# A change to a kernel

A Trainium2 kernel in Tile for eight cores. Each change is traced through the code before it is run; then its result is given, and at the end why.

## The inputs

From the reference program:

~~~python
kernel_name = 'mk_flamingo_gated_d1_seqx_r8_43b7f8'
~~~

The reference program's inputs, by name, type and shape, before any split over the cores:

~~~text
x: bfloat16 [32, 100, 128]
ctx_512: bfloat16 [32, 1444, 64]
g_xattn: bfloat16 [1]
g_ffn: bfloat16 [1]
L0_xattn_Wq: bfloat16 [128, 128]
L0_xattn_Wkv: bfloat16 [256, 64]
L0_xattn_Wo: bfloat16 [128, 128]
L0_ffn_wqkv: bfloat16 [24, 128]
L0_ffn_w1: bfloat16 [8, 704, 128]
L0_ffn_w2: bfloat16 [8, 128, 352]
~~~

## The kernel

This version passes the check below.

~~~python
import contextlib
import concourse.bass as bass
import concourse.tile as tile
from concourse import mybir
from concourse.masks import make_identity
DT = mybir.dt
AF = mybir.ActivationFunctionType
ALU = mybir.AluOpType
AX = mybir.AxisListType
ET = mybir.EngineType
BF, F16, F32, F32R, I32 = DT.bfloat16, DT.float16, DT.float32, DT.float32r, DT.int32
NB, NQ, NK, D, L = 4, 100, 1444, 128, 64
NH, HD = 16, 8
E, F = 8, 352
SHIFT = 8.0
SCALE = HD ** -0.5
CORES = ("core_a", "core_b", "hbm")
KMAP = {}
for _s in range(6):
    for _p in range(2):
        KMAP[2 * _s + _p] = (_s if _p == 0 else 4 + _s) if _s < 4 else (8 + (_s - 4) if _p == 0 else 10 + (_s - 4))
def input_shard_spec():
    return {"x": (CORES, None, None), "ctx_512": (CORES, None, None)}
def kernel(tc, ins, outs):
    nc = tc.nc
    out = outs[0]
    x, ctx = ins["x"], ins["ctx_512"]
    V, G, A, T = nc.vector, nc.gpsimd, nc.scalar, nc.tensor
    with (
        tc.sbuf_pool(name="const", bufs=1) as cp,
        tc.sbuf_pool(name="work", bufs=2) as wp,
        tc.sbuf_pool(name="pbuf", bufs=4) as pb,
        tc.tile_pool(name="dram", bufs=1, space=bass.MemoryType.DRAM) as dp,
        contextlib.ExitStack() as stack,
        tc.manual_schedule(engines={ET.PE, ET.Activation, ET.DVE, ET.Pool, ET.SP}),
    ):
        pools = {}
        def ring(dtype=F32):
            return pools["m"].tile([128, 2, 512 if dtype == F32 else 1024], dtype, name="sc", tag="sc", bufs=3)
        def misc_tile(dtype=F32):
            return pools["m"].tile([128, 512 if dtype == F32 else 1024], dtype, name="misc", tag="misc", bufs=1)
        x_sb = cp.tile([NQ, NB, D], BF, name="x_sb")
        zz = cp.tile([128, NB, 12, L], BF, name="zz")
        wq_sb = cp.tile([128, D], BF, name="wq_sb")
        wk_sb = cp.tile([128, 2, L], BF, name="wk_sb")
        wo_sb = cp.tile([128, D], BF, name="wo_sb")
        wg_sb = cp.tile([24, D], BF, name="wg_sb")
        w1T = cp.tile([128, 2, E * F], BF, name="w1T")
        w2_sb = cp.tile([128, E, F], BF, name="w2_sb")
        g2 = cp.tile([128, 2], BF, name="g2")
        wrm = cp.tile([128, 512], BF, name="wrm")
        V.memset(wrm[:], 0.0)
        G.memset(zz[:, :, 11, :], 0.0)
        nc.sync.dma_start(out=x_sb[:, 0, :], in_=x[0, :, :])
        nc.sync.dma_start(out=zz[:, 0, 0:11, :], in_=ctx[0, 0:1408, :].rearrange("(p c) l -> p c l", p=128))
        nc.sync.dma_start(out=wk_sb[:], in_=ins["L0_xattn_Wkv"][:, :].rearrange("(a p) l -> p a l", a=2))
        nc.sync.dma_start(out=wq_sb[:], in_=ins["L0_xattn_Wq"][:, :])
        for par in range(2):
            nc.sync.dma_start(out=zz[64 * par : 64 * par + 36, par::2, 11, :], in_=ctx[par::2, 1408:1444, :].rearrange("b p l -> p b l"))
        nc.sync.dma_start(out=x_sb[:, 1:4, :], in_=x[1:4, :, :].rearrange("b t d -> t b d"))
        nc.sync.dma_start(out=zz[:, 1:4, 0:11, :], in_=ctx[1:4, 0:1408, :].rearrange("b (p c) l -> p b c l", p=128))
        nc.sync.dma_start(out=wo_sb[:], in_=ins["L0_xattn_Wo"][:, :])
        nc.sync.dma_start(out=wg_sb[:], in_=ins["L0_ffn_wqkv"][:, :])
        nc.sync.dma_start(out=g2[:, 0:1], in_=ins["g_xattn"][:].partition_broadcast(128))
        nc.sync.dma_start(out=g2[:, 1:2], in_=ins["g_ffn"][:].partition_broadcast(128))
        nc.sync.dma_start(out=w2_sb[:], in_=ins["L0_ffn_w2"][:, :, :].rearrange("e h f -> h e f"))
        w1d = dp.tile([2, E * F, D], BF, name="w1d")
        for a in range(2):
            nc.sync.dma_start(out=w1d[a].rearrange("(e f) h -> e f h", e=E), in_=ins["L0_ffn_w1"][:, a * F : (a + 1) * F, :])
        for a in range(2):
            nc.sync.dma_start_transpose(w1T[:, a : a + 1, :], w1d[a])
        idf = cp.tile([128, 128], F32, name="idf")
        idb = cp.tile([128, 128], BF, name="idb")
        hmask = cp.tile([128, 4], F32, name="hmask")
        nshift = cp.tile([128, 1], F32, name="nshift")
        nhalf = cp.tile([128, 4], F32, name="nhalf")
        tri = cp.tile([128, 8, 8], F32, name="tri")
        th = cp.tile([128, 2], F32, name="th")
        V.memset(nshift[:], 1.0)
        A.activation(th[:, 0:1], nshift[:], AF.Sqrt)
        make_identity(nc, idf[:])
        V.tensor_copy(idb[:], idf[:])
        V.tensor_reduce(hmask[:], idf[:].rearrange("p (g j d) -> p j g d", g=4, j=4), axis=AX.XY, op=ALU.add)
        V.memset(nhalf[:], -0.5)
        st = cp.tile([NQ, NB, 6], F32, name="st")
        mv = cp.tile([NQ, NB, 2], F32, name="mv")
        ve = cp.tile([NQ, NB], F32, name="ve")
        rs = cp.tile([NQ, NB], F32, name="rs")
        xn = cp.tile([NQ, NB, D], F32, name="xn")
        def rsqrt(dst, v, var, w):
            G.tensor_scalar(v, var, 1e-5, None, op0=ALU.add)
            G.tensor_tensor(dst, v, nhalf[0:NQ, 0:w], op=ALU.pow)
        def ln1_stats(b0, b1):
            for b in range(b0, b1):
                V.bn_stats(st[:, b, :], x_sb[:, b, :])
            for b in range(b0, b1):
                V.bn_aggr(mv[:, b, :], st[:, b, :])
            if b0 == 0:
                A.activation(ve[:, 0:1], mv[:, 0, 1:2], AF.Sqrt, bias=1e-5)
                A.activation(th[:, 0:1], nshift[:], AF.Exp)
                V.reciprocal(rs[:, 0:1], ve[:, 0:1])
            else:
                rsqrt(rs[:, b0:b1], ve[:, b0:b1], mv[:, b0:b1, 1], b1 - b0)
        def ln1_norm(b0, b1):
            for b in range(b0, b1):
                V.tensor_scalar(xn[:, b, :], x_sb[:, b, :], mv[:, b, 0:1], rs[:, b : b + 1], op0=ALU.subtract, op1=ALU.mult)
        def ln1(b0, b1):
            ln1_stats(b0, b1)
            ln1_norm(b0, b1)
        wqT = cp.tile([128, 128], F32, name="wqT")
        woT = cp.tile([128, 128], F32, name="woT")
        wgT = cp.tile([128, 24], F32, name="wgT")
        wkT = cp.tile([128, 128], BF, name="wkT")
        wvT = cp.tile([128, 128], BF, name="wvT")
        kt = [cp.tile([128, 12, 128], F32R, name=f"kt{b}") for b in range(NB)]
        zt = [cp.tile([128, 6, 128], BF, name=f"zt{b}") for b in range(NB)]
        vp = [cp.tile([128, 2, 6, 4, 40], F16, name=f"vp{b}") for b in range(NB)]
        for b in range(NB):
            G.memset(vp[b][:, :, :, :, 16:24], 1.0)
        xnT = cp.tile([128, NB * NQ], F32, name="xnT")
        qm = cp.tile([128, NB, 4, NQ], F32R, name="qm")
        H = (slice(0, 64), slice(64, 128))
        def zt_mm(b, m, s0=0, s1=6):
            for s in range(s0, s1):
                T.transpose(m[:, s * 128 : (s + 1) * 128], zz[:, b, 2 * s : 2 * s + 2, :].rearrange("p a l -> p (a l)"), idb[:])
        def zt_cp(b, m, E2, s0=0, s1=6):
            E2(zt[b][:, s0:s1, :].rearrange("p s k -> p (s k)"), m[:, s0 * 128 : s1 * 128])
        def k_mm(b, s0, s1, banks, o=0):
            for par in range(2):
                T.matmul(banks[par][:, o : o + 128 * (s1 - s0)], wkT[H[par], :], zt[b][H[par], s0:s1, :], start=True, stop=True)
        def v_mm(b, s0, s1, banks, o=0):
            for s in range(s0, s1):
                for par in range(2):
                    T.matmul(banks[par][:, o + 128 * (s - s0) : o + 128 * (s - s0 + 1)], zt[b][H[par], s, :], wvT[H[par], :], start=True, stop=True)
        def k_cp(b, s0, s1, src, E2, par=None):
            n = s1 - s0
            k0 = 0 if s0 == 0 else 8
            if par is None:
                E2(kt[b][:, k0 : k0 + 2 * n, :].rearrange("p (a c) k -> p a (c k)", a=2), src)
            else:
                E2(kt[b][:, k0 + par * n : k0 + (par + 1) * n, :].rearrange("p c k -> p (c k)"), src)
        def v_cp(b, s0, s1, src, E2):
            for lo, d in ((0, 0), (16, 24)):
                E2(
                    vp[b][:, :, s0:s1, :, d : d + 16].rearrange("p a s g m -> p a (s g) m"),
                    src.rearrange("p a (x m) -> p a x m", m=32)[:, :, :, lo : lo + 16],
                )
        def kv_mm(b, i):
            if i == 0:
                t = ring(BF)
                zt_mm(b, t[:, 0, :])
                return t
            t = ring()
            bk = (t[:, 0, :], t[:, 1, :])
            if i == 1:
                k_mm(b, 0, 4, bk)
            elif i == 2:
                k_mm(b, 4, 6, bk)
                v_mm(b, 4, 6, bk, 256)
            else:
                v_mm(b, 0, 4, bk)
            return t
        def kv_cp(b, i, t):
            c = V.tensor_copy
            if i == 0:
                zt_cp(b, t[:, 0, :], c)
            elif i == 1:
                k_cp(b, 0, 4, t[:], c)
            elif i == 2:
                k_cp(b, 4, 6, t[:, :, 0:256], c)
                v_cp(b, 4, 6, t[:, :, 256:512], c)
            else:
                v_cp(b, 0, 4, t[:], c)
        def s_mm(b, c, h):
            ps = ring()
            for gg in range(2):
                g = 2 * h + gg
                r = slice(32 * g, 32 * g + 32)
                if c < 11:
                    T.matmul(ps[:, gg, 0:400], kt[b][r, KMAP[c], :], qm[r, b, :, :].rearrange("p j q -> p (j q)"), start=True, stop=True)
                else:
                    for par in range(2):
                        T.matmul(ps[H[par], gg, 0:400], kt[b + par][r, KMAP[11], H[par]], qm[r, b + par, :, :].rearrange("p j q -> p (j q)"), start=True, stop=True)
            return ps
        def s_act(p, h, ps):
            A.activation(p[:, 2 * h : 2 * h + 2, :], ps[:, :, 0:400], AF.Exp, bias=-SHIFT, scale=SCALE)
        def av(os, b, c, p, first, last):
            r0, r1 = (0, 128) if c < 11 else (64 * (b % 2), 64 * (b % 2) + 36)
            for w, (lo, hi, c0) in enumerate(((0, 300, 0), (300, 400, 8))):
                for g in range(4):
                    T.matmul(os[32 * g : 32 * g + 32, lo:hi], vp[b][r0:r1, c % 2, c // 2, g, c0 : c0 + 32], p[r0:r1, g, lo:hi], start=first and w == 0, stop=last, skip_group_check=True)
        w2T = cp.tile([128, 22, 128], BF, name="w2T")
        def small_weights():
            A.activation(th[:], g2[:], AF.Tanh)
            V.tensor_scalar(th[:, 1:2], th[:, 1:2], 0.5, None, op0=ALU.mult)
            mt = misc_tile(BF)
            T.transpose(mt[:, 0:128], wo_sb[:], idb[:])
            T.transpose(mt[:, 128:152], wg_sb[:], idb[0:24, 0:24])
            V.tensor_scalar(woT[:], mt[:, 0:128], th[:, 0:1], None, op0=ALU.mult)
            V.tensor_copy(wgT[:], mt[:, 128:152])
            G.memset(tri[:], 1.0)
            G.affine_select(out=tri[:], in_=tri[:], pattern=[[1, 8], [-1, 8]], compare_op=ALU.is_gt, fill=0.0, base=0, channel_multiplier=0)
            yield
        def w2_steps():
            for n0 in range(0, 22, 5):
                n1 = min(n0 + 5, 22)
                mt = misc_tile(BF)
                for c in range(n0, n1):
                    T.transpose(mt[:, 128 * (c - n0) : 128 * (c - n0) + 128], w2_sb[:].rearrange("p e f -> p (e f)")[:, c::22], idb[:])
                V.tensor_copy(w2T[:, n0:n1, :].rearrange("p c h -> p (c h)"), mt[:, 0 : (n1 - n0) * 128])
                yield
        x1s = cp.tile([NQ, NB, D], F32, name="x1s")
        xn2b = cp.tile([128, NB, NQ], BF, name="xn2b")
        gateB = cp.tile([128, NB, NQ], BF, name="gateB")
        res = [cp.tile([128, 2 if i == 0 else 1, D], BF, name=f"res{i}") for i in range(3)]
        for r in res:
            G.memset(r[96:128, :, :], 0.0)
        every = [cp.tile([128, 8, 2 if i == 0 else 1, D], BF, name=f"every{i}") for i in range(3)]
        RES = {0: (0, 0), 1: (0, 1), 2: (1, 0), 3: (2, 0)}
        def post(os, b, tail):
            osb = wp.tile([128, 400], F32, name="osb")
            if tail:
                A.copy(osb[:, 0:200], os[:, 0:200])
                V.tensor_copy(osb[:, 200:400], os[:, 200:400])
            else:
                V.tensor_copy(osb[:], os[:, 0:400])
            yield
            ot = misc_tile()
            for j in range(4):
                T.transpose(ot[0:NQ, 128 * j : 128 * j + 128], osb[:, NQ * j : NQ * j + NQ], idf[:])
            otv = ot[0:NQ, :].rearrange("p (j g r) -> p j g r", j=4, g=4)
            r = wp.tile([NQ, 4, 4], F32, name="rcp")
            V.reciprocal(r[:, 0:3, :], otv[:, 0:3, :, 16])
            V.reciprocal(r[:, 3, :], otv[:, 3, :, 8])
            on = wp.tile([NQ, 4, 4, 8], F32, name="on")
            for j in range(4):
                o0 = (0, 8, 24, 24)[j]
                V.tensor_tensor(on[:, :, j, :], otv[:, j, :, o0 : o0 + 8], r[:, j, :].unsqueeze(2).to_broadcast([NQ, 4, 8]), op=ALU.mult)
            yield
            mt = misc_tile()
            T.transpose(mt[:, 0:NQ], on[:].rearrange("p g j d -> p (g j d)"), idf[0:NQ, 0:NQ])
            onT = wp.tile([128, NQ], F32, name="onT")
            V.tensor_copy(onT[:], mt[:, 0:NQ])
            yield
            ma = misc_tile()
            T.matmul(ma[0:NQ, 0:128], onT[:], woT[:], start=True, stop=True)
            x1 = x1s[:, b, :]
            V.tensor_tensor(x1, ma[0:NQ, 0:128], x_sb[:, b, :], op=ALU.add)
            st2 = wp.tile([NQ, 6], F32, name="st2")
            mv2 = wp.tile([NQ, 2], F32, name="mv2")
            rs2 = wp.tile([NQ, 1], F32, name="rs2")
            ve2 = wp.tile([NQ, 1], F32, name="ve2")
            V.bn_stats(st2[:], x1)
            V.bn_aggr(mv2[:], st2[:])
            rsqrt(rs2[:], ve2[:], mv2[:, 1:2], 1)
            yield
            xn2 = wp.tile([NQ, D], F32, name="xn2")
            V.tensor_scalar(xn2[:], x1, mv2[:, 0:1], rs2[:], op0=ALU.subtract, op1=ALU.mult)
            yield
            mx = misc_tile()
            T.transpose(mx[:, 0:NQ], xn2[:], idf[0:NQ, 0:NQ])
            xn2T = wp.tile([128, NQ], F32, name="xn2T")
            V.tensor_copy(xn2T[:], mx[:, 0:NQ])
            if tail:
                A.copy(xn2b[:, b, :], mx[:, 0:NQ])
            else:
                G.tensor_copy(xn2b[:, b, :], xn2T[:])
            yield
            mg = misc_tile()
            T.matmul(mg[0:NQ, 0:24], xn2T[:], wgT[:], start=True, stop=True)
            qkv = wp.tile([NQ, 24], F32, name="qkv")
            V.tensor_copy(qkv[:], mg[0:NQ, 0:24])
            S3 = [NQ, 8, 8]
            pr = wp.tile(S3, F32, name="g_pr")
            mx8 = wp.tile([NQ, 8], F32, name="g_mx")
            V.tensor_tensor(pr[:], qkv[:, 0:8].unsqueeze(2).to_broadcast(S3), qkv[:, 8:16].unsqueeze(1).to_broadcast(S3), op=ALU.mult)
            V.tensor_reduce(mx8[:], pr[:], axis=AX.X, op=ALU.max)
            V.tensor_tensor(pr[:], pr[:], mx8[:].unsqueeze(2).to_broadcast(S3), op=ALU.subtract)
            yield
            ex = wp.tile([NQ, 2, 8, 8], F32, name="g_ex")
            nd = wp.tile([NQ, 2, 8], F32, name="g_nd")
            rd = wp.tile([NQ, 8], F32, name="g_rd")
            lg = wp.tile([NQ, 8], F32, name="g_lg")
            A.activation(ex[:, 0, :, :], pr[:], AF.Exp)
            V.tensor_tensor(ex[:, 1, :, :], ex[:, 0, :, :], qkv[:, 16:24].unsqueeze(1).to_broadcast(S3), op=ALU.mult)
            V.tensor_reduce(nd[:], ex[:], axis=AX.X, op=ALU.add)
            V.reciprocal(rd[:], nd[:, 0, :])
            V.tensor_tensor(lg[:], nd[:, 1, :], rd[:], op=ALU.mult)
            m1 = wp.tile([NQ, 1], F32, name="g_m1")
            V.tensor_reduce(m1[:], lg[:], axis=AX.X, op=ALU.max, negate=True)
            yield
            el = wp.tile([NQ, 8], F32, name="g_el")
            A.activation(el[:], lg[:], AF.Exp, bias=m1[:])
            gab = wp.tile([NQ, 8, 2, 8], F32, name="g_ab")
            num = wp.tile([NQ, 8], F32, name="g_num")
            other = lg[:].unsqueeze(1).to_broadcast(S3)
            own = lg[:].unsqueeze(2).to_broadcast(S3)
            V.tensor_tensor(gab[:, :, 0, :], other, own, op=ALU.is_gt)
            V.tensor_tensor(gab[:, :, 1, :], other, own, op=ALU.is_equal)
            V.tensor_tensor(gab[:, :, 1, :], gab[:, :, 1, :], tri[0:NQ], op=ALU.mult)
            V.tensor_reduce(num[:], gab[:], axis=AX.XY, op=ALU.add)
            yield
            gs = wp.tile([NQ, 1], F32, name="g_s")
            gt = wp.tile([NQ, 8], F32, name="g_t")
            V.scalar_tensor_tensor(gt[:], num[:], 2.0, el[:], op0=ALU.is_lt, op1=ALU.mult)
            V.tensor_reduce(gs[:], gt[:], axis=AX.X, op=ALU.add)
            V.reciprocal(gs[:], gs[:])
            V.tensor_scalar(gt[:], gt[:], gs[:], th[0:NQ, 1:2], op0=ALU.mult, op1=ALU.mult)
            gr = wp.tile([NQ, 8, 16], F32, name="g_r")
            V.tensor_copy(gr[:], gt[:].unsqueeze(2).to_broadcast([NQ, 8, 16]))
            yield
            mr = misc_tile()
            T.transpose(mr[:, 0:NQ], gr[:].rearrange("p e i -> p (e i)"), idf[0:NQ, 0:NQ])
            V.tensor_copy(gateB[:, b, :], mr[:, 0:NQ])
            yield
        FC = [(0, 4), (4, 8), (8, 12), (12, 16), (16, 19), (19, 22)]
        hgs = {}
        def f_mm(b, k):
            c0, c1 = FC[k]
            pf = ring()
            for a in range(2):
                for c in range(c0, c1):
                    T.matmul(pf[:, a, (c - c0) * NQ : (c - c0 + 1) * NQ], w1T[:, a, c::22], xn2b[:, b, :], start=True, stop=True)
            return pf
        def f_act(b, k, pf, tail=False):
            c0, c1 = FC[k]
            n = (c1 - c0) * NQ
            if k == 0:
                hgs[b] = wp.tile([128, 22, NQ], BF, name="hg")
            t = wp.tile([128, 4 * NQ], BF, name="f_t")
            u = wp.tile([128, 4 * NQ], BF, name="f_u")
            h = wp.tile([128, 4, NQ], BF, name="f_h")
            A.activation(t[:, 0:n], pf[:, 0, 0:n], AF.Tanh, scale=0.5)
            if tail:
                gsb = wp.tile([128, 4 * NQ], BF, name="f_g")
                A.copy(gsb[:, 0:n], pf[:, 1, 0:n])
                gin = gsb[:, 0:n]
            else:
                gin = pf[:, 1, 0:n]
            V.scalar_tensor_tensor(u[:, 0:n], t[:, 0:n], 1.0, pf[:, 0, 0:n], op0=ALU.add, op1=ALU.mult)
            V.tensor_tensor(h[:, 0 : c1 - c0, :].rearrange("p a q -> p (a q)"), u[:, 0:n], gin, op=ALU.mult)
            return h
        def f_gate(b, k, h, E2):
            c0, c1 = FC[k]
            E2.tensor_tensor(hgs[b][:, c0:c1, :], h[:, 0 : c1 - c0, :], gateB[:, b, :].unsqueeze(1).to_broadcast([128, c1 - c0, NQ]), op=ALU.mult)
        def w2_mm(b, py, c0, c1):
            for c in range(c0, c1):
                T.matmul(py[0:NQ, 0:128], hgs[b][:, c, :], w2T[:, c, :], start=c == 0, stop=c == 21)
        def f_out(b, py):
            i, s = RES[b]
            V.tensor_tensor(res[i][0:NQ, s, :], py[0:NQ, 0:128], x1s[:, b, :], op=ALU.add)
        def f_second(b):
            yield
            py = misc_tile()
            w2_mm(b, py, 0, 7)
            yield "hold"
            w2_mm(b, py, 7, 14)
            yield "hold"
            w2_mm(b, py, 14, 22)
            f_out(b, py)
            yield
        def send(i):
            n = every[i].shape[2] * D
            ev = every[i][:].rearrange("p r b d -> p r (b d)")
            with tc.collective(replica_groups=[list(range(8))], shared_outs=[ev], sems=1) as cc:
                (recv,) = cc.sems
                inc = cc.remote_dma_broadcast_einops(ev, res[i][:].rearrange("p b d -> p (b d)"), remote_sem=recv, repeat="R p f -> S p R f")
                cc.wait_inc(recv, inc, acquire=[ev])
            b0, b1 = ((0, 2), (2, 3), (3, 4))[i]
            for b in range(b0, b1):
                o = out[:, :, :].rearrange("(r b) t d -> b t r d", b=NB)[b]
                for hf in range(2):
                    (nc.sync if hf else (A if i == 2 else nc.sync)).dma_start(out=o[:, 4 * hf : 4 * hf + 4, :], in_=every[i][0:NQ, 4 * hf : 4 * hf + 4, b - b0, :])
        pools["m"] = stack.enter_context(tc.psum_pool(name="ps", bufs=1))
        def spin(n, t=None):
            t = misc_tile() if t is None else t
            for _ in range(n):
                T.matmul(t[:], wrm[:, 0:128], wrm[:], start=True, stop=True)
        spin(7)
        tz = ring(BF)[:, 0, :]
        tk = (ring(), ring())
        tw = pools["m"].tile([128, 1024], BF, name="os", bufs=1)
        tq = misc_tile(BF)
        ln1(0, 1)
        zt_mm(0, tz, 0, 4)
        zt_cp(0, tz, V.tensor_copy, 0, 4)
        for par in range(2):
            T.transpose(tw[H[par], 0:128], wk_sb[:, 0, :], idb[:])
        for par in range(2):
            T.transpose(tw[H[par], 128:256], wk_sb[:, 1, :], idb[:])
        V.tensor_copy(wkT[:], tw[:, 0:128])
        T.transpose(tq[:, 0:128], wq_sb[:], idb[:])
        A.copy(wqT[:], tq[:, 0:128])
        tx = misc_tile()
        T.transpose(tx[:, 0:NQ], xn[:, 0, :], idf[0:NQ, 0:NQ])
        V.tensor_copy(xnT[:, 0:NQ], tx[:, 0:NQ])
        k_mm(0, 0, 4, (tk[0][:, 0, :], tk[1][:, 0, :]))
        tp = misc_tile()
        T.matmul(tp[:, 0:NQ], wqT[:], xnT[:, 0:NQ], start=True, stop=True)
        zt_mm(0, tz, 4, 6)
        k_cp(0, 0, 4, tk[0][:, 0, :], A.copy, 0)
        V.tensor_tensor(qm[:, 0, :, :], tp[:, 0:NQ].unsqueeze(1).to_broadcast([128, 4, NQ]), hmask[:].unsqueeze(2).to_broadcast([128, 4, NQ]), op=ALU.mult)
        A.copy(wvT[:], tw[:, 128:256])
        k_cp(0, 0, 4, tk[1][:, 0, :], V.tensor_copy, 1)
        zt_cp(0, tz, V.tensor_copy, 4, 6)
        left = {}
        oss = {}
        def seq(*gens):
            for g in gens:
                yield from g
        def rest_q():
            ln1_stats(1, 4)
            yield
            ln1_norm(1, 4)
            yield
            mx = misc_tile()
            for b in range(1, NB):
                T.transpose(mx[:, (b - 1) * NQ : b * NQ], xn[:, b, :], idf[0:NQ, 0:NQ])
            V.tensor_copy(xnT[:, NQ : NB * NQ], mx[:, 0 : 3 * NQ])
            yield
            for b in range(1, NB):
                mq = misc_tile()
                T.matmul(mq[:, 0:NQ], wqT[:], xnT[:, b * NQ : (b + 1) * NQ], start=True, stop=True)
                V.tensor_tensor(qm[:, b, :, :], mq[:, 0:NQ].unsqueeze(1).to_broadcast([128, 4, NQ]), hmask[:].unsqueeze(2).to_broadcast([128, 4, NQ]), op=ALU.mult)
                yield
        KV = [("K", b, i) for b in (1, 2, 3) for i in range(4)]
        FF = [("F", b, i) for b in (0, 1) for i in range(6)]
        SS, XX = [], {}
        for b in range(NB):
            for c in range(12 if b % 2 == 0 else 11):
                if c % 2 == 1 and KV:
                    XX[len(SS)] = KV.pop(0)
                if b >= 2 and c % 2 == 0 and FF:
                    XX[len(SS)] = FF.pop(0)
                SS.append((b, c))
        assert not KV and not FF
        N = len(SS)
        state = {}
        gens = [seq(rest_q(), small_weights(), w2_steps())]
        def pop():
            while gens:
                try:
                    next(gens[0])
                    return True
                except StopIteration:
                    gens.pop(0)
            return False
        def mm(n, h):
            if n < N:
                state[n, h] = s_mm(*SS[n], h)
        mm(0, 0)
        mm(0, 1)
        for i in (3, 2):
            kv_cp(0, i, kv_mm(0, i))
        pend = p = None
        def finish():
            b, c, p = pend
            if c == 0:
                oss[b] = pools["m"].tile([128, 512], F32, name="os", bufs=1)
            if c < 11:
                av(oss[b], b, c, p, c == 0, False)
            else:
                left[b] = left[b + 1] = p
            if c == (11 if b % 2 == 0 else 10):
                av(oss[b], b, 11, left[b], False, True)
                if b < NB - 1:
                    gp = post(oss[b], b, False)
                    next(gp)
                    gens.append(seq(iter([None]), gp))
        for n in range(N):
            b, c = SS[n]
            X = XX.get(n)
            p = cp.tile([128, 4, 4 * NQ], F16, name=f"pl{b}") if c == 11 else pb.tile([128, 4, 4 * NQ], F16, name="p")
            if X is None:
                mm(n + 1, 0)
                mm(n + 1, 1)
                if pend is not None:
                    finish()
                if not pop():
                    spin(1)
                for h in range(2):
                    s_act(p, h, state.pop((n, h)))
            else:
                xt = (kv_mm if X[0] == "K" else f_mm)(X[1], X[2])
                if pend is not None:
                    finish()
                mm(n + 1, 0)
                if X[0] == "K":
                    kv_cp(X[1], X[2], xt)
                pop()
                mm(n + 1, 1)
                for h in range(2):
                    s_act(p, h, state.pop((n, h)))
                if X[0] == "F":
                    h = f_act(X[1], X[2], xt)
                    f_gate(X[1], X[2], h, G)
                    if X[2] == 5:
                        gens.append(f_second(X[1]))
            pend = (b, c, p)
        finish()
        while gens:
            pop()
        send(0)
        gp = post(oss[3], 3, True)
        for st_ in range(4):
            next(gp)
        for k in range(6):
            pf = f_mm(2, k)
            hh = f_act(2, k, pf)
            f_gate(2, k, hh, G)
            next(gp, None)
        for _ in gp:
            pass
        py = misc_tile()
        w2_mm(2, py, 0, 22)
        f_out(2, py)
        send(1)
        for k in range(6):
            pf = f_mm(3, k)
            hh = f_act(3, k, pf, True)
            f_gate(3, k, hh, V)
        py = misc_tile()
        w2_mm(3, py, 0, 22)
        f_out(3, py)
        send(2)
~~~

## The check

Each version is built for the chip and then run in the instruction-level simulator with its race detector on. The run must end, and the outputs must be finite and agree with the reference within bounds. A version can fail by a data race, a semaphore race, a deadlock, NaN or inf, wrong values, a read of memory that it has not written, or a refusal by the build. The simulator fills memory that was never written with NaN and refuses most reads of bytes that still belong to an earlier tile. Tile gives a tile its slot at its first write; tiles of one tag take their slots in the order in which the code first writes them, while other ready work may be reordered; a deadlock over slots is found when the kernel is built.

## Change 1, to the kernel above

~~~diff
--- before.py
+++ after.py
@@ -35,8 +35,10 @@
         tc.manual_schedule(engines={ET.PE, ET.Activation, ET.DVE, ET.Pool, ET.SP}),
     ):
         pools = {}
+        turn = [0]
         def ring(dtype=F32):
-            return pools["m"].tile([128, 2, 512 if dtype == F32 else 1024], dtype, name="sc", tag="sc", bufs=3)
+            turn[0] += 1
+            return pools["m"].tile([128, 2, 512 if dtype == F32 else 1024], dtype, name="sc", tag=f"sc{turn[0] % 3}", bufs=1)
         def misc_tile(dtype=F32):
             return pools["m"].tile([128, 512 if dtype == F32 else 1024], dtype, name="misc", tag="misc", bufs=1)
         x_sb = cp.tile([NQ, NB, D], BF, name="x_sb")
@@ -171,8 +173,8 @@
                 v_cp(b, 4, 6, t[:, :, 256:512], c)
             else:
                 v_cp(b, 0, 4, t[:], c)
-        def s_mm(b, c, h):
-            ps = ring()
+        def s_mm(b, c, h, ps=None):
+            ps = ring() if ps is None else ps
             for gg in range(2):
                 g = 2 * h + gg
                 r = slice(32 * g, 32 * g + 32)
@@ -372,37 +374,39 @@
                 for hf in range(2):
                     (nc.sync if hf else (A if i == 2 else nc.sync)).dma_start(out=o[:, 4 * hf : 4 * hf + 4, :], in_=every[i][0:NQ, 4 * hf : 4 * hf + 4, b - b0, :])
         pools["m"] = stack.enter_context(tc.psum_pool(name="ps", bufs=1))
-        def spin(n, t=None):
-            t = misc_tile() if t is None else t
-            for _ in range(n):
-                T.matmul(t[:], wrm[:, 0:128], wrm[:], start=True, stop=True)
-        spin(7)
+        def spin(t, *ws):
+            for w in ws:
+                T.matmul(t[:, 0:w], wrm[:, 0:128], wrm[:, 0:w], start=False, stop=False, skip_group_check=True)
+        turn[0] = 1
+        s0 = ring()
+        V.memset(s0[:, 0, :], 0.0)
+        turn[0] = 0
+        spin(s0[:, 0, :], *[512] * 6)
         tz = ring(BF)[:, 0, :]
-        tk = (ring(), ring())
         tw = pools["m"].tile([128, 1024], BF, name="os", bufs=1)
-        tq = misc_tile(BF)
         ln1(0, 1)
-        zt_mm(0, tz, 0, 4)
-        zt_cp(0, tz, V.tensor_copy, 0, 4)
-        for par in range(2):
-            T.transpose(tw[H[par], 0:128], wk_sb[:, 0, :], idb[:])
-        for par in range(2):
-            T.transpose(tw[H[par], 128:256], wk_sb[:, 1, :], idb[:])
-        V.tensor_copy(wkT[:], tw[:, 0:128])
-        T.transpose(tq[:, 0:128], wq_sb[:], idb[:])
-        A.copy(wqT[:], tq[:, 0:128])
+        zt_mm(0, tz)
+        zt_cp(0, tz, V.tensor_copy)
+        for i in range(2):
+            for par in range(2):
+                T.transpose(tw[H[par], 128 * i : 128 * i + 128], wk_sb[:, i, :], idb[:])
+        T.transpose(tw[:, 256:384], wq_sb[:], idb[:])
+        spin(s0[:, 0, :], 256)
         tx = misc_tile()
         T.transpose(tx[:, 0:NQ], xn[:, 0, :], idf[0:NQ, 0:NQ])
+        V.tensor_copy(wkT[:], tw[:, 0:128])
+        A.copy(wqT[:], tw[:, 256:384])
         V.tensor_copy(xnT[:, 0:NQ], tx[:, 0:NQ])
-        k_mm(0, 0, 4, (tk[0][:, 0, :], tk[1][:, 0, :]))
+        turn[0] = 2
+        tk = ring()
+        k_mm(0, 0, 4, (tk[:, 0, :], tk[:, 1, :]))
         tp = misc_tile()
         T.matmul(tp[:, 0:NQ], wqT[:], xnT[:, 0:NQ], start=True, stop=True)
-        zt_mm(0, tz, 4, 6)
-        k_cp(0, 0, 4, tk[0][:, 0, :], A.copy, 0)
+        k_cp(0, 0, 4, tk[:, 0, :], A.copy, 0)
         V.tensor_tensor(qm[:, 0, :, :], tp[:, 0:NQ].unsqueeze(1).to_broadcast([128, 4, NQ]), hmask[:].unsqueeze(2).to_broadcast([128, 4, NQ]), op=ALU.mult)
         A.copy(wvT[:], tw[:, 128:256])
-        k_cp(0, 0, 4, tk[1][:, 0, :], V.tensor_copy, 1)
-        zt_cp(0, tz, V.tensor_copy, 4, 6)
+        k_cp(0, 0, 4, tk[:, 1, :], V.tensor_copy, 1)
+        spin(s0[:, 0, :], 512, 512, 256)
         left = {}
         oss = {}
         def seq(*gens):
@@ -423,7 +427,7 @@
                 T.matmul(mq[:, 0:NQ], wqT[:], xnT[:, b * NQ : (b + 1) * NQ], start=True, stop=True)
                 V.tensor_tensor(qm[:, b, :, :], mq[:, 0:NQ].unsqueeze(1).to_broadcast([128, 4, NQ]), hmask[:].unsqueeze(2).to_broadcast([128, 4, NQ]), op=ALU.mult)
                 yield
-        KV = [("K", b, i) for b in (1, 2, 3) for i in range(4)]
+        KV = [("K", 0, 2)] + [("K", b, i) for b in (1, 2, 3) for i in range(4)]
         FF = [("F", b, i) for b in (0, 1) for i in range(6)]
         SS, XX = [], {}
         for b in range(NB):
@@ -433,14 +437,16 @@
                 if b >= 2 and c % 2 == 0 and FF:
                     XX[len(SS)] = FF.pop(0)
                 SS.append((b, c))
+        XX[0] = ("K", 0, 3)
         assert not KV and not FF
         N = len(SS)
         state = {}
         gens = [seq(rest_q(), small_weights(), w2_steps())]
+        held = [False]
         def pop():
             while gens:
                 try:
-                    next(gens[0])
+                    held[0] = next(gens[0]) == "hold"
                     return True
                 except StopIteration:
                     gens.pop(0)
@@ -448,10 +454,9 @@
         def mm(n, h):
             if n < N:
                 state[n, h] = s_mm(*SS[n], h)
-        mm(0, 0)
+        turn[0] = 2
+        state[0, 0] = s_mm(*SS[0], 0, s0)
         mm(0, 1)
-        for i in (3, 2):
-            kv_cp(0, i, kv_mm(0, i))
         pend = p = None
         def finish():
             b, c, p = pend
@@ -476,26 +481,25 @@
                 mm(n + 1, 1)
                 if pend is not None:
                     finish()
-                if not pop():
-                    spin(1)
-                for h in range(2):
-                    s_act(p, h, state.pop((n, h)))
+                if n >= 1 and oss.get(SS[n - 1][0]) is not None and SS[n - 1][1] != (11 if SS[n - 1][0] % 2 == 0 else 10):
+                    spin(oss[SS[n - 1][0]][:], 400, 240)
+                pop()
             else:
                 xt = (kv_mm if X[0] == "K" else f_mm)(X[1], X[2])
+                if X[0] == "K":
+                    kv_cp(X[1], X[2], xt)
+                pop()
                 if pend is not None:
                     finish()
                 mm(n + 1, 0)
-                if X[0] == "K":
-                    kv_cp(X[1], X[2], xt)
-                pop()
                 mm(n + 1, 1)
-                for h in range(2):
-                    s_act(p, h, state.pop((n, h)))
-                if X[0] == "F":
-                    h = f_act(X[1], X[2], xt)
-                    f_gate(X[1], X[2], h, G)
-                    if X[2] == 5:
-                        gens.append(f_second(X[1]))
+            for h in range(2):
+                s_act(p, h, state.pop((n, h)))
+            if X is not None and X[0] == "F":
+                h = f_act(X[1], X[2], xt)
+                f_gate(X[1], X[2], h, G)
+                if X[2] == 5:
+                    gens.append(f_second(X[1]))
             pend = (b, c, p)
         finish()
         while gens:
~~~

### Trace

1. Hunks in order.
 - `ring`: the tag becomes `sc{turn % 3}` with `bufs=1`. That is three two-bank tags, chosen by a Python counter.
 - `s_mm`: takes an optional ready tile `ps`.
 - Prologue: `spin` accumulates zeros (`start=False`) into a given tile. `s0` is memset, then spun on. `tz` takes all six transposes of batch 0. `tw` also holds Wq at columns 256:384. `tk` is one two-bank tile.
 - `KV` gains `("K", 0, 2)` at the front, and `XX[0] = ("K", 0, 3)`. The block `for i in (3, 2): kv_cp(0, i, kv_mm(0, i))` goes.
 - `pop` records `held`.
 - Score (0,0) is written into `s0`.
 - Main loop: with no X, `spin` writes into `oss`. With an X, `kv_cp` and `pop` now precede `finish` and the scores. `s_act` and `f_act` come after both branches.

2. PSUM space. Each `sc` tag is 2 x 2 KiB, two banks, so three tags take six. `os` and `misc` take one each. The sum is 8 banks, as before.

3. Tags in the prologue. `turn[0] = 1`, then `ring()` gives 2, so `s0` is sc2. After `turn[0] = 0`, `tz` is sc1. After `turn[0] = 2`, `tk` has count 3, sc0. Later `turn[0] = 2` and `mm(0, 1)` gives 3, sc0, replacing `tk`, whose readers are the two `k_cp` calls traced earlier. At n=0 `kv_mm(0, 3)` has count 4, sc1, replacing `tz`, already read by `zt_cp`. No tag is asked for while its holder still needs a write.

4. Does the forward wait close into a cycle? At n=0 `mm(1, 0)` has count 5, sc2, and must wait for `s_act(0, 0)`, traced later. That ACT instruction needs only the score in `s0` and the fresh `p`; no later PE work feeds it. `mm(1, 1)` is sc0 and waits for `s_act(0, 1)`.
 Middle, n=23 (an F): scores hold a and b, `xt` holds c, `mm(24, *)` takes a and b after `s_act(23)`. At n=24 `xt` wants c and waits for `f_act(23)`, whose ACT and DVE work depends on the earlier `f_mm` and earlier pops.
 A plain trip: scores a, b; the next take c, then a after `s_act(n, 0)`. At n=45 `mm(46)` makes no tile. The waits all point at work that can proceed.

5. Zeros on `s0`. `V.memset(s0[:, 0, :], 0.0)` initialises the whole bank, and `wrm` is zero from its own memset. The Trainium skill's PSUM page says a matmul without `first_mm` adds where the bit is set and overwrites where it is clear; both leave 0. `s_mm` then uses `start=True` over 0:400 in both banks, and `s_act` reads only 0:400. Bank 1 is first written by `s_mm`. The spin uses all 128 rows and the score 32 rows, both including row group 0, in one queue. Whether the builder minds the spins' missing `stop` is not printed; those matmuls carry `skip_group_check=True`.

6. Could the zeros on `os` wipe sums? `spin(oss[...][:], 400, 240)` follows `finish`. After c=0, `av` has written columns 0:300 with `start=True` and 300:400 with it False, in all four 32-row quadrants. Every bit in 0:400 is thus set, so adding zero changes nothing. The next batch's tile appears inside `finish` at c=0, before its first spin. When the previous chunk was last (11 or 10) the condition skips the spin; the copy to `osb` is by then already traced, inside `finish`.

7. `tw`, `tk` and shared banks. `wkT` is read by DVE and `wqT` by ACT from the same bank. Both use the one tile `tw`, and Tile serialises two engines on one bank of a tensor. `A.copy(wvT[:], tw[:, 128:256])` precedes `oss[0]` in that tag. The ACT and DVE copies of `tk` take different banks. Columns 256:384 of bf16 end at 768 bytes, inside the bank.

8. Batch 0 keys and values, whose block was removed. At n=0 `kv_cp(0, 3)` fills vp slots 0..3, and the first `av` is in `finish` at n=1. K chunks 0..7 come from the prologue. `("K", 0, 2)` runs at n=1 and fills slots 4,5; the first user is c=8, scored at n=7. All of `zt[0]` is copied by the single `zt_cp`.

9. The list shift. KV now has 13 entries: n=1,3,5,7,9,11, then 13,15,17,19,21, then 24,26. Batch 1 finishes at n=9 and is scored from n=11. Its tail block `kt[1]` (entry (1,2), n=7) is needed by `mm(11)` at n=10. Batch 2 ends at n=17, scored from n=22. Batch 3's (3,2) is at n=24, needed at n=33 for chunk 11 of batch 2; (3,3) at n=26. `qm[1]` is made by the pop at n=3. The assertion holds, as six F fit in each of batches 2 and 3.

10. Pop before finish: could `gateB` be late? The first generator has 6+1+5=12 steps, n=0..11. `post(0)` joins at n=12, in a plain trip where finish comes first; its None is at n=12 and ten yields run 13..22. `gateB[0]` is written at n=22, and `f_gate(0, 0)` is at n=23.
 At n=23 pop empties the list, then finish adds `post(1)`: None at 24, yields 25..34. `gateB[1]` is written at n=34 and first used at n=35. The margin is a single trip, but the order is right. `xn2b[1]` comes at n=29, before `f_mm` at n=35.

11. `f_second(0)` joins at n=33, after `post(1)`. It idles at 35 and holds `py` in `misc` over 36..38. Spins no longer use `misc`, and `post(2)` stands behind it in the list, so no other misc tile intervenes. `hg` needs two slots, for batches 0 and 1; `hgs[2]` comes after `while gens` has drained. The removed names `tq` and old `spin(1)` have no remaining reader or caller.

12. Weighing. No read precedes its writer, no bank is shared unordered, and no slot wait closes a loop. The riskiest new access is the zero accumulation into `os`, closed by `av` having set every bit in 0:400; the one-trip margin of `gateB[1]` closes by count. What remains is an unseen group check on the `s0` spins. The version should pass.

Verdict before the run: it passes the check (chance of passing: 82 in 100).

### Result

The version passed the check.

## Why change 1 passed

A near version deadlocked:

~~~text
concourse.bass_interp.DeadlockException: Deadlock detected!
Tile misc_1376 (needed by I-1377, InstMatmult from kernel.py::380) is waiting for a slot of tag 'misc' (without tag= or offset=, a tile's tag is its name) of pool 'ps' (bufs=1); all of that tag's slots are held by misc_1368.
If the tiles on a line above must be live at the same time, raise bufs= for their tag or give some of them another tag.
Core 0, ins I-1382, InstMatmult from kernel.py::325 deadlocked waiting for instruction I-1377, InstMatmult from kernel.py::380 to start in instruction I-1382
[cut]
~~~

From that version to this one (the hunks that bear on the fault; 6 others are left out):

~~~diff
--- before.py
+++ after.py
@@ -375,9 +375,12 @@
                     (nc.sync if hf else (A if i == 2 else nc.sync)).dma_start(out=o[:, 4 * hf : 4 * hf + 4, :], in_=every[i][0:NQ, 4 * hf : 4 * hf + 4, b - b0, :])
         pools["m"] = stack.enter_context(tc.psum_pool(name="ps", bufs=1))
-        def spin(n, w=512):
-            t = misc_tile()
-            for _ in range(n):
-                T.matmul(t[:, 0:w], wrm[:, 0:128], wrm[:, 0:w], start=True, stop=True)
-        spin(6)
+        def spin(t, *ws):
+            for w in ws:
+                T.matmul(t[:, 0:w], wrm[:, 0:128], wrm[:, 0:w], start=False, stop=False, skip_group_check=True)
+        turn[0] = 1
+        s0 = ring()
+        V.memset(s0[:, 0, :], 0.0)
+        turn[0] = 0
+        spin(s0[:, 0, :], *[512] * 6)
         tz = ring(BF)[:, 0, :]
         tw = pools["m"].tile([128, 1024], BF, name="os", bufs=1)
@@ -475,6 +482,7 @@
                 if pend is not None:
                     finish()
+                if n >= 1 and oss.get(SS[n - 1][0]) is not None and SS[n - 1][1] != (11 if SS[n - 1][0] % 2 == 0 else 10):
+                    spin(oss[SS[n - 1][0]][:], 400, 240)
                 pop()
-                spin(1)
             else:
                 xt = (kv_mm if X[0] == "K" else f_mm)(X[1], X[2])
~~~

The tightest place is the single `misc` slot. `f_second(0)` takes `py = misc_tile()` at n=36 and keeps it over two `yield "hold"` points, until `f_out` at n=38. Any `misc` tile first written in between waits for PE work queued behind it.

In the near version `spin` began with `t = misc_tile()`, and `spin(1)` stood after `pop()` in every plain trip. n=36 (batch 3, chunk 1) is plain, so its spin came right after the first seven `w2_mm` matmuls. The ids fit: `misc_1368`, seven instructions, `misc_1376`, then I-1377, the spin's matmul. It waits for the slot of `misc_1368`. That slot is freed only after the other 15 `w2_mm` matmuls and `f_out`, all queued later. I-1382, by its place the first `f_mm` matmul of n=37, waits behind I-1377. The message gives the slot wait; the code gives the order.

Here `spin(oss[SS[n - 1][0]][:], 400, 240)` takes no new tile. It adds zero, from the zeroed `wrm`, with `start=False`, to columns whose bits `av` has set, and the chunk test skips it once the sum has been evacuated. The kernel before change 1 was protected by `if not pop():`, since a held `py` means that a generator still exists.

The trace in hindsight. The forecast was right. Step 11 decided it: `py` held over n=36 to 38, spins no longer on `misc`, and `post(2)` behind it in the list. Step 6 closed the price of that choice, zeros added to live sums. Recounted: KV trips 1 to 11, 13 to 21, 24 and 26; twelve first pops; `gateB[0]` at n=22 and `gateB[1]` at n=34; tags sc2, sc1, sc0. The pass settles the doubt about a group check on the `s0` spins in the build and simulator; a chip was not run.

To carry over. When filler matmuls are added beside a generator that keeps a tile of a one-slot tag across yields, check whether the filler takes a new tile of that tag before the held tile's last use on the same queue. If it writes into a live accumulator instead, check that it adds zero where the bits are set and stops before the sum is read out.
